# Hand-synchronised fused kernel: two attention layers, a binary-weight conv block with batch norms, and a 4×4 whitening layer

A Trainium2 kernel in raw Bass, reviewed for correctness before it was run.

## The reference

~~~python
import numpy as np
import jax
import jax.numpy as jnp
def _softmax(x, axis=-1):
    return jax.nn.softmax(x, axis=axis)
def _gelu(x):
    return jax.nn.gelu(x, approximate=True)
def _silu(x):
    return jax.nn.silu(x)
def _sigmoid(x):
    return jax.nn.sigmoid(x)
def _layernorm(x, axis=-1, eps=1e-05):
    m = jnp.mean(x, axis=axis, keepdims=True)
    v = jnp.var(x, axis=axis, keepdims=True)
    return (x - m) / jnp.sqrt(v + eps)
def _scatter_add(tgt, idx, src, axis=0):
    return tgt.at[idx].add(src)
def _segment_sum(src, seg, n):
    return jax.ops.segment_sum(src, seg, n)
kernel_name = 'mk_conv_seq_d4_conv_nchw256_r4_f172ab'
def setup_inputs(seed: int=0):
    np.random.seed(seed)
    _w = jnp.asarray
    def _rec_inputs():
        import jax
        import jax.numpy as jnp
        _gk = jax.random.key(seed)
        x = 7.22e-05 + 1 * jax.random.normal(jax.random.fold_in(_gk, 1), (8, 64, 16, 16), jnp.float32)
        return x
    x = _rec_inputs()
    def _L0_conv_setup():
        import jax, jax.numpy as jnp
        import numpy as np
        key = jax.random.key(seed)
        ks = jax.random.split(key, 6)
        B, C, W, H = (8, 64, 16, 16)
        Cq, Cv = (C // 8, C // 2)
        x = jax.random.normal(ks[0], (B, C, W, H), dtype=jnp.float32)
        Wq = jax.random.normal(ks[1], (Cq, C), dtype=jnp.float32) / np.sqrt(C)
        Wk = jax.random.normal(ks[2], (Cq, C), dtype=jnp.float32) / np.sqrt(C)
        Wv = jax.random.normal(ks[3], (Cv, C), dtype=jnp.float32) / np.sqrt(C)
        Wo = jax.random.normal(ks[4], (C, Cv), dtype=jnp.float32) / np.sqrt(Cv)
        gamma = jax.random.normal(ks[5], (1,), dtype=jnp.float32) * 0.1
        return {'x': x, 'Wq': Wq, 'bq': jnp.zeros((Cq,), jnp.float32), 'Wk': Wk, 'bk': jnp.zeros((Cq,), jnp.float32), 'Wv': Wv, 'bv': jnp.zeros((Cv,), jnp.float32), 'Wo': Wo, 'bo': jnp.zeros((C,), jnp.float32), 'gamma': gamma}
    _L0_conv_all = _L0_conv_setup()
    _L0_conv_in = {k: v for k, v in _L0_conv_all.items() if k in ('Wq', 'bq', 'Wk', 'bk', 'Wv', 'bv', 'Wo', 'bo', 'gamma')}
    del _L0_conv_all
    def _L1_conv_setup():
        import jax, jax.numpy as jnp
        import numpy as np
        TEMPERATURE = 1.0
        key = jax.random.key(seed)
        ks = jax.random.split(key, 7)
        B, C, H, W = (4, 64, 16, 16)
        Cqk = C // 8
        s = 0.02
        return {'x': jax.random.normal(ks[0], (B, C, H, W), dtype=jnp.float32), 'Wq': jax.random.normal(ks[1], (Cqk, C), dtype=jnp.float32) * s, 'bq': jax.random.normal(ks[2], (Cqk,), dtype=jnp.float32) * s, 'Wk': jax.random.normal(ks[3], (Cqk, C), dtype=jnp.float32) * s, 'bk': jax.random.normal(ks[4], (Cqk,), dtype=jnp.float32) * s, 'Wv': jax.random.normal(ks[5], (C, C), dtype=jnp.float32) * s, 'bv': jax.random.normal(ks[6], (C,), dtype=jnp.float32) * s}
    _L1_conv_all = _L1_conv_setup()
    _L1_conv_in = {k: v for k, v in _L1_conv_all.items() if k in ('Wq', 'bq', 'Wk', 'bk', 'Wv', 'bv')}
    del _L1_conv_all
    def _L2_conv_setup():
        import jax, jax.numpy as jnp
        import numpy as np
        EPS = 1e-05
        def batch_norm(x, gamma, beta):
            mean = jnp.mean(x, axis=(0, 2, 3), keepdims=True)
            var = jnp.mean((x - mean) ** 2, axis=(0, 2, 3), keepdims=True)
            xhat = (x - mean) * jax.lax.rsqrt(var + EPS)
            return xhat * gamma[None, :, None, None] + beta[None, :, None, None]
        def quantize_w1bit(w):
            E = jax.lax.stop_gradient(jnp.mean(jnp.abs(w)))
            wq = E * jnp.sign(w)
            return w + jax.lax.stop_gradient(wq - w)
        def conv3x3(x, w):
            return jax.lax.conv_general_dilated(x, w, window_strides=(1, 1), padding=((1, 1), (1, 1)), dimension_numbers=('NCHW', 'OIHW', 'NCHW'))
        key = jax.random.key(seed)
        ks = jax.random.split(key, 3)
        B, Cin, Cout, H, W = (32, 64, 64, 56, 56)
        return {'x': jax.random.normal(ks[0], (B, Cin, H, W), jnp.float32), 'gamma0': jnp.ones((Cin,), jnp.float32), 'beta0': jnp.zeros((Cin,), jnp.float32), 'w0': jax.random.normal(ks[1], (Cout, Cin, 3, 3), jnp.float32) * 0.05, 'gamma1': jnp.ones((Cout,), jnp.float32), 'beta1': jnp.zeros((Cout,), jnp.float32), 'w1': jax.random.normal(ks[2], (Cout, Cout, 3, 3), jnp.float32) * 0.05}
    _L2_conv_all = _L2_conv_setup()
    _L2_conv_in = {k: v for k, v in _L2_conv_all.items() if k in ('gamma0', 'beta0', 'w0', 'gamma1', 'beta1', 'w1')}
    del _L2_conv_all
    def _L3_conv_setup():
        import jax, jax.numpy as jnp
        import numpy as np
        EPS = 1e-05
        key = jax.random.key(seed)
        k1, k2, k3 = jax.random.split(key, 3)
        B, C, H, W = (32, 64, 56, 56)
        Cq = C // 4
        x = jax.random.normal(k1, (B, C, H, W), jnp.float32)
        weight = jnp.eye(4, dtype=jnp.float32)[:, :, None] + 0.1 * jax.random.normal(k2, (4, 4, Cq), jnp.float32)
        bias = 0.1 * jax.random.normal(k3, (4, Cq), jnp.float32)
        return {'x': x, 'weight': weight, 'bias': bias}
    _L3_conv_all = _L3_conv_setup()
    _L3_conv_in = {k: v for k, v in _L3_conv_all.items() if k in ('weight', 'bias')}
    del _L3_conv_all
    return {'x': x, 'L0_conv_Wq': _L0_conv_in['Wq'], 'L0_conv_bq': _L0_conv_in['bq'], 'L0_conv_Wk': _L0_conv_in['Wk'], 'L0_conv_bk': _L0_conv_in['bk'], 'L0_conv_Wv': _L0_conv_in['Wv'], 'L0_conv_bv': _L0_conv_in['bv'], 'L0_conv_Wo': _L0_conv_in['Wo'], 'L0_conv_bo': _L0_conv_in['bo'], 'L0_conv_gamma': _L0_conv_in['gamma'], 'L1_conv_Wq': _L1_conv_in['Wq'], 'L1_conv_bq': _L1_conv_in['bq'], 'L1_conv_Wk': _L1_conv_in['Wk'], 'L1_conv_bk': _L1_conv_in['bk'], 'L1_conv_Wv': _L1_conv_in['Wv'], 'L1_conv_bv': _L1_conv_in['bv'], 'L2_conv_gamma0': _L2_conv_in['gamma0'], 'L2_conv_beta0': _L2_conv_in['beta0'], 'L2_conv_w0': _L2_conv_in['w0'], 'L2_conv_gamma1': _L2_conv_in['gamma1'], 'L2_conv_beta1': _L2_conv_in['beta1'], 'L2_conv_w1': _L2_conv_in['w1'], 'L3_conv_weight': _L3_conv_in['weight'], 'L3_conv_bias': _L3_conv_in['bias']}
def reference(x, L0_conv_Wq, L0_conv_bq, L0_conv_Wk, L0_conv_bk, L0_conv_Wv, L0_conv_bv, L0_conv_Wo, L0_conv_bo, L0_conv_gamma, L1_conv_Wq, L1_conv_bq, L1_conv_Wk, L1_conv_bk, L1_conv_Wv, L1_conv_bv, L2_conv_gamma0, L2_conv_beta0, L2_conv_w0, L2_conv_gamma1, L2_conv_beta1, L2_conv_w1, L3_conv_weight, L3_conv_bias):
    import jax
    import jax.numpy as jnp
    def _L0_conv_ref(x, Wq, bq, Wk, bk, Wv, bv, Wo, bo, gamma):
        import jax, jax.numpy as jnp
        import numpy as np
        B, C, W, H = x.shape
        N = W * H
        xf = x.reshape(B, C, N)
        q = jnp.einsum('oc,bcn->bno', Wq, xf) + bq
        k = jnp.einsum('oc,bcn->bon', Wk, xf) + bk[:, None]
        v = jnp.einsum('oc,bcn->bon', Wv, xf) + bv[:, None]
        energy = jnp.einsum('bno,bom->bnm', q, k)
        attn = jax.nn.softmax(energy, axis=-1)
        out = jnp.einsum('bcj,bij->bci', v, attn)
        out = jnp.einsum('oc,bcn->bon', Wo, out) + bo[:, None]
        out = out.reshape(B, C, W, H)
        return gamma * out + x
    def _L1_conv_ref(x, Wq, bq, Wk, bk, Wv, bv):
        import jax, jax.numpy as jnp
        import numpy as np
        TEMPERATURE = 1.0
        B, C, H, W = x.shape
        N = H * W
        xf = x.reshape(B, C, N)
        q = jnp.einsum('oc,bcn->bno', Wq, xf) + bq
        k = jnp.einsum('oc,bcn->bon', Wk, xf) + bk[:, None]
        attn = jax.nn.softmax(jnp.einsum('bno,bom->bnm', q, k), axis=-1)
        v = jnp.einsum('oc,bcn->bon', Wv, xf) + bv[:, None]
        out = jnp.einsum('bcn,bmn->bcm', v, attn).reshape(B, C, H, W)
        return x + out * TEMPERATURE
    def _L2_conv_ref(x, gamma0, beta0, w0, gamma1, beta1, w1):
        import jax, jax.numpy as jnp
        import numpy as np
        EPS = 1e-05
        def batch_norm(x, gamma, beta):
            mean = jnp.mean(x, axis=(0, 2, 3), keepdims=True)
            var = jnp.mean((x - mean) ** 2, axis=(0, 2, 3), keepdims=True)
            xhat = (x - mean) * jax.lax.rsqrt(var + EPS)
            return xhat * gamma[None, :, None, None] + beta[None, :, None, None]
        def quantize_w1bit(w):
            E = jax.lax.stop_gradient(jnp.mean(jnp.abs(w)))
            wq = E * jnp.sign(w)
            return w + jax.lax.stop_gradient(wq - w)
        def conv3x3(x, w):
            return jax.lax.conv_general_dilated(x, w, window_strides=(1, 1), padding=((1, 1), (1, 1)), dimension_numbers=('NCHW', 'OIHW', 'NCHW'))
        out = jax.nn.relu(batch_norm(x, gamma0, beta0))
        shortcut = x
        out = conv3x3(out, quantize_w1bit(w0))
        out = jax.nn.relu(batch_norm(out, gamma1, beta1))
        out = conv3x3(out, quantize_w1bit(w1))
        return out + shortcut
    def _L3_conv_ref(x, weight, bias):
        import jax, jax.numpy as jnp
        import numpy as np
        EPS = 1e-05
        B, C, H, W = x.shape
        Cq = C // 4
        N = B * H * W
        xq = jnp.transpose(x.reshape(B, 4, Cq, H, W), (1, 0, 2, 3, 4))
        mean = xq.mean(axis=(1, 3, 4))
        xc = xq - mean[:, None, :, None, None]
        perm = jnp.transpose(xc, (2, 0, 1, 3, 4)).reshape(Cq, 4, N)
        cov = jnp.einsum('cqn,cpn->cqp', perm, perm) / N
        A = cov + EPS * jnp.eye(4, dtype=x.dtype)
        L = jnp.linalg.cholesky(A)
        U = jnp.swapaxes(L, -1, -2)
        z = jax.scipy.linalg.solve_triangular(U, perm, lower=False)
        z = jnp.transpose(z.reshape(Cq, 4, B, H, W), (1, 2, 0, 3, 4))
        out = jnp.einsum('pqc,qbchw->pbchw', weight, z) + bias[:, None, :, None, None]
        return jnp.transpose(out, (1, 0, 2, 3, 4)).reshape(B, C, H, W)
    def _gn(v, G=32, eps=1e-05):
        B_, C_, H_, W_ = v.shape
        g = v.reshape(B_, G, C_ // G, H_, W_)
        m = jnp.mean(g, axis=(2, 3, 4), keepdims=True)
        s = jnp.var(g, axis=(2, 3, 4), keepdims=True)
        return ((g - m) / jnp.sqrt(s + eps)).reshape(v.shape)
    def _ln_c(v, eps=1e-06):
        m = jnp.mean(v, axis=1, keepdims=True)
        s = jnp.var(v, axis=1, keepdims=True)
        return (v - m) / jnp.sqrt(s + eps)
    def _ln_t(v, eps=1e-05):
        m = jnp.mean(v, axis=-1, keepdims=True)
        s = jnp.var(v, axis=-1, keepdims=True)
        return (v - m) / jnp.sqrt(s + eps)
    def _to_tokens(v):
        B_, C_, H_, W_ = v.shape
        return v.reshape(B_, C_, H_ * W_).transpose(0, 2, 1)
    def _from_tokens(t, like):
        B_, C_, H_, W_ = like.shape
        return t.transpose(0, 2, 1).reshape(B_, C_, H_, W_)
    x = _L0_conv_ref(x, L0_conv_Wq, L0_conv_bq, L0_conv_Wk, L0_conv_bk, L0_conv_Wv, L0_conv_bv, L0_conv_Wo, L0_conv_bo, L0_conv_gamma)
    x = _L1_conv_ref(x, L1_conv_Wq, L1_conv_bq, L1_conv_Wk, L1_conv_bk, L1_conv_Wv, L1_conv_bv)
    x = _L2_conv_ref(x, L2_conv_gamma0, L2_conv_beta0, L2_conv_w0, L2_conv_gamma1, L2_conv_beta1, L2_conv_w1)
    x = _L3_conv_ref(x, L3_conv_weight, L3_conv_bias)
    return x
_drawn_inputs = setup_inputs
def setup_inputs(seed=0):
    import zlib
    import numpy as np
    out = dict(_drawn_inputs(seed))
    spreads = {'L0_conv_bq': (0.0, 0.8),
     'L0_conv_bk': (0.0, 0.8),
     'L0_conv_bv': (0.0, 0.8),
     'L0_conv_bo': (0.0, 0.8),
     'L2_conv_gamma0': (1.0, 0.2),
     'L2_conv_beta0': (0.0, 0.1),
     'L2_conv_gamma1': (1.0, 0.2),
     'L2_conv_beta1': (0.0, 0.1)}
    factors = {'L1_conv_Wq': 8.0,
     'L1_conv_bq': 8.0,
     'L1_conv_Wk': 8.0,
     'L1_conv_bk': 8.0,
     'L1_conv_Wv': 4.996,
     'L1_conv_bv': 8.0}
    for name, (base, spread) in spreads.items():
        noise = np.random.default_rng([zlib.crc32(name.encode()), seed]).standard_normal(out[name].shape)
        drawn = base * np.exp(spread * noise) if base else spread * noise
        out[name] = jnp.asarray(drawn.astype(out[name].dtype))
    for name, factor in factors.items():
        out[name] = (out[name] * factor).astype(out[name].dtype)
    return out
~~~

## The kernel

A first version; none has passed the check yet.

The kernel runs all four layers on one core with all activations resident in SBUF, holding two image groups on the 128 partitions and block-diagonal weights. Attention is software-pipelined over eight (layer, pair) trips: a row maximum is fed back through a spare contraction row, and a ones block next to the values yields the softmax sums. The binary convolutions use exact power-of-two taps on a padded fp16 high/low split of the activations. The last layer forms per-quaternion covariances on TensorE, eliminates an augmented 4×8 system per partition, and applies the result as one final matmul.

~~~python
from contextlib import ExitStack
import concourse.bass as bass
import numpy as np
from concourse import mybir
F32 = mybir.dt.float32
F16 = mybir.dt.float16
BF16 = mybir.dt.bfloat16
U32 = mybir.dt.uint32
ALU = mybir.AluOpType
ACT = mybir.ActivationFunctionType
AX = mybir.AxisListType
P = 128
B, C, H, W = 8, 64, 16, 16
G = 2
PAIRS = B // G
N = H * W
CH = N // P
FREE = PAIRS * N
LAYERS = 2
ITERS = LAYERS * PAIRS
CQ = C // 8
CV = C // 2
AUG = 32
TAPS = 9
WP = W + 2
IMG = (H + 2) * WP
HALF = 512
IMGS = HALF // N
HALVES = FREE // HALF
Q = 4
CJ = C // Q
NTOT = B * N
BN_EPS = 1e-5
FP16_ROOM = 128.0
(P_BQ0, P_BK0, P_BQ1, P_BK1, P_GAMMA, P_BO, P_BV0, P_BV1, P_BNG0, P_BNB0, P_BNG1, P_BNB1,
 P_BIAS3) = range(13)
P_W3 = 13
P_COLS = P_W3 + Q * Q
K_ID = 0
K_AVG = K_ID + P
K_DIF = K_AVG + P
K_REP = K_DIF + P
K_ONES = K_REP + Q * P
K_MASKJ = K_ONES + P
K_MASKF = K_MASKJ + C
K_HOT = K_MASKF + P
K_EPSI = K_HOT + Q
K_MH = K_EPSI + Q * Q
K_COLS = K_MH + 1
A_Q0, A_K0, A_V0, A_O0, A_Q1, A_K1, A_V1 = (P * n for n in range(7))
A_COLS = 7 * P
def constants():
    part = np.arange(P)
    same_c = part[:, None] % C == part[None, :] % C
    same_g = part[:, None] // C == part[None, :] // C
    k = np.zeros((P, K_COLS), np.float32)
    k[:, K_ID:K_ID + P] = np.eye(P)
    k[:, K_AVG:K_AVG + P] = 0.5 * same_c
    k[:, K_DIF:K_DIF + P] = np.where(same_c, np.where(same_g, 0.5, -0.5), 0)
    for q in range(Q):
        k[:C, K_REP + q * P:K_REP + (q + 1) * P] = (
            (part[:C, None] // CJ == q) & (part[:C, None] % CJ == part[None, :] % CJ))
    k[:, K_ONES:K_ONES + P] = 1.0 / (P * C * TAPS)
    k[:, K_MASKJ:K_MASKJ + C] = part[:, None] % CJ == part[None, :C] % CJ
    k[:, K_MASKF:K_MASKF + P] = same_g & (part[:, None] % CJ == part[None, :] % CJ)
    k[:, K_HOT:K_HOT + Q] = (part[:, None] % C) // CJ == np.arange(Q)
    k[:, K_EPSI:K_EPSI + Q * Q] = BN_EPS * np.eye(Q).ravel()
    k[:, K_MH] = -0.5
    return k
def build(nc, x, attn_w, params, consts, conv_w, out):
    with ExitStack() as ctx:
        def sb(name, shape, dt=F32):
            return ctx.enter_context(nc.sbuf_tensor(name, shape, dt))
        def sem(name):
            return ctx.enter_context(nc.semaphore(name))
        xs = [sb(f"x{n}", [P, FREE]) for n in range(LAYERS + 1)]
        aw = sb("aw", [P, A_COLS])
        prm = sb("prm", [P, P_COLS])
        kst = sb("kst", [P, K_COLS])
        cw = [sb(f"cw{n}", [P, TAPS, C]) for n in range(2)]
        wv0 = sb("wv0", [P, P])
        const0 = sb("const0", [P, 1])
        qs = sb("qs", [P, 2, N])
        ks = sb("ks", [P, 2, N])
        vt = sb("vt", [P, 2, CH, 3 * C])
        negmax = sb("negmax", [P, 2, G, CH])
        probs = sb("probs", [P, 2, G, CH, N])
        recip = sb("recip", [P, N])
        mixed = sb("mixed", [P, N])
        stats = [sb(f"stats{n}", [P, 6 * k]) for n, k in ((0, PAIRS), (1, HALVES), (2, HALVES))]
        mv = [sb(f"mv{n}", [P, 2]) for n in range(3)]
        comb = [sb(f"comb{n}", [P, 3]) for n in range(3)]
        var = [sb(f"var{n}", [P, 1]) for n in range(2)]
        rstd = [sb(f"rstd{n}", [P, 1]) for n in range(2)]
        bn_s = [sb(f"bn_s{n}", [P, 1]) for n in range(2)]
        bn_b = [sb(f"bn_b{n}", [P, 1]) for n in range(2)]
        bn_t = [sb(f"bn_t{n}", [P, 8]) for n in range(2)]
        sign = [sb(f"sign{n}", [P, TAPS, C]) for n in range(2)]
        taps = [sb(f"taps{n}", [P, TAPS, P], BF16) for n in range(2)]
        wabs = [sb(f"wabs{n}", [P, 1]) for n in range(2)]
        emean = sb("emean", [P, 2])
        act32 = sb("act32", [P, FREE])
        act_hi = [sb(f"act_hi{n}", [P, PAIRS, H + 2, WP], F16) for n in range(2)]
        act_lo = [sb(f"act_lo{n}", [P, PAIRS, H + 2, WP], F16) for n in range(2)]
        y = sb("y", [P, FREE])
        yc = sb("yc", [P, FREE])
        yt = sb("yt", [P, FREE // P, P])
        gmask = sb("gmask", [C, Q, CJ])
        cov = sb("cov", [C, Q])
        tt = sb("tt", [P, Q, 2 * Q])
        upd = sb("upd", [P, Q, 2 * Q])
        piv = sb("piv", [P, Q])
        prod = sb("prod", [P, Q, Q])
        coef = sb("coef", [P, Q])
        final_w = sb("final_w", [P, G, Q, CJ])
        res = sb("res", [P, FREE])
        banks = [ctx.enter_context(nc.psum_tensor(f"bank{n}", [P, HALF], F32)) for n in range(8)]
        pb_qk, pb_v, pb_neg, pb_pv = banks[0], banks[1], banks[2], banks[3]
        pb_s, pb_t = banks[4:6], banks[6:8]
        pb_conv = [banks[0:2], banks[4:6]]
        pb_small = banks[3]
        pb_e = banks[2]
        pb_yt = [banks[0], banks[1]]
        pb_gram = banks[2]
        pb_out = banks[6:8]
        x_in = [sem(f"x_in{n}") for n in range(PAIRS)]
        aw_in, prm_in, kst_in = sem("aw_in"), sem("prm_in"), sem("kst_in")
        cw_in = [sem(f"cw_in{n}") for n in range(2)]
        ones_set = sem("ones_set")
        pads_set = sem("pads_set")
        wv0_mm, wv0_set = sem("wv0_mm"), sem("wv0_set")
        qk_mm, qk_out = sem("qk_mm"), sem("qk_out")
        v_mm, v_out = sem("v_mm"), sem("v_out")
        s_mm, max_out = sem("s_mm"), sem("max_out")
        neg_mm, neg_out = sem("neg_mm"), sem("neg_out")
        t_mm, exp_out = sem("t_mm"), sem("exp_out")
        pv_mm, pv_read, x_out = sem("pv_mm"), sem("pv_read"), sem("x_out")
        dve_step, w3_set = sem("dve_step"), sem("w3_set")
        sign_out, taps_out = sem("sign_out"), sem("taps_out")
        wabs_out, e_mm, e_out = sem("wabs_out"), sem("e_mm"), sem("e_out")
        bn_v = sem("bn_v")
        comb_mm = sem("comb_mm")
        var_out, rstd_out, bn_out = sem("var_out"), sem("rstd_out"), sem("bn_out")
        act_out, hi_out, lo_out = sem("act_out"), sem("hi_out"), sem("lo_out")
        conv_mm = sem("conv_mm")
        y_out, yc_out = sem("y_out"), sem("yc_out")
        yt_mm, yt_out = sem("yt_mm"), sem("yt_out")
        gram_mm, cov_out, rep_mm = sem("gram_mm"), sem("cov_out"), sem("rep_mm")
        piv_in, piv_out, chol = sem("piv_in"), sem("piv_out"), sem("chol")
        fw_out, fin_mm, res_out, stored = sem("fw_out"), sem("fin_mm"), sem("res_out"), sem("stored")
        block = ctx.enter_context(nc.Block())
        def x_of(i):
            lay, b = divmod(i, PAIRS)
            return xs[lay][:, b * N:(b + 1) * N]
        def wait_x(eng, i):
            if i < PAIRS:
                eng.wait_ge(x_in[i], 16)
            else:
                eng.wait_ge(x_out, i - PAIRS + 1)
        def padded(t, h):
            return t[:, h * IMGS:(h + 1) * IMGS, 1:H + 1, 1:W + 1]
        def imgs(ap):
            return ap.rearrange("p (b r w) -> p b r w", b=IMGS, r=H)
        @block.sync
        def _(sp):
            sp.dma_start(xs[0][:, 0:N], x[:, 0:N]).then_inc(x_in[0], 16)
            for b in range(1, PAIRS):
                sp.dma_start(xs[0][:, b * N:(b + 1) * N], x[:, b * N:(b + 1) * N]).then_inc(x_in[b], 16)
            for n in range(2):
                sp.dma_start(cw[n][:], conv_w[n].rearrange("p (t c) -> p t c", t=TAPS)).then_inc(cw_in[n], 16)
            for k in range(2 * HALVES):
                sp.wait_ge(res_out, k + 1)
                cols = slice(k * N, (k + 1) * N)
                sp.dma_start(out[:, cols], res[:, cols]).then_inc(stored, 16)
            sp.wait_ge(stored, 16 * 2 * HALVES)
        @block.gpsimd
        def _(pool):
            nc.gpsimd.memset(vt[:, :, :, C:2 * C], 1.0).then_inc(ones_set, 1)
            for n in range(2):
                nc.gpsimd.memset(taps[n][:], 0.0).then_inc(pads_set, 1)
                nc.gpsimd.memset(act_hi[n][:], 0.0).then_inc(pads_set, 1)
                nc.gpsimd.memset(act_lo[n][:], 0.0).then_inc(pads_set, 1)
            pool.wait_ge(kst_in, 16)
            mh = kst[:, K_MH:K_MH + 1]
            for n in range(2):
                pool.wait_ge(var_out, n + 1)
                nc.gpsimd.tensor_tensor(rstd[n][:], var[n][:], mh, ALU.pow).then_inc(rstd_out, 1)
            for j in range(Q):
                pool.wait_ge(piv_in, j + 1)
                nc.gpsimd.tensor_tensor(piv[:, j:j + 1], tt[:, j, j:j + 1], mh, ALU.pow).then_inc(piv_out, 1)
        @block.scalar
        def _(act):
            act.dma_start(aw[:, 0:4 * P], attn_w[:, 0:4 * P]).then_inc(aw_in, 16)
            act.dma_start(prm[:], params).then_inc(prm_in, 16)
            act.dma_start(kst[:], consts).then_inc(kst_in, 16)
            act.dma_start(aw[:, 4 * P:], attn_w[:, 4 * P:]).then_inc(aw_in, 16)
            act.wait_ge(prm_in, 16)
            act.wait_ge(wv0_mm, 1)
            nc.scalar.activation(wv0[:], pb_e[:, 0:P], ACT.Identity,
                                 scale=prm[:, P_GAMMA:P_GAMMA + 1]).then_inc(wv0_set, 1)
            def project_out(i):
                act.wait_ge(qk_mm, i + 1)
                if i >= 2:
                    act.wait_ge(t_mm, 2 * (i - 1))
                bq, bk = (P_BQ0, P_BK0) if i < PAIRS else (P_BQ1, P_BK1)
                nc.scalar.activation(qs[:, i % 2, :], pb_qk[:, 0:N], ACT.Identity,
                                     bias=prm[:, bq:bq + 1]).then_inc(qk_out, 1)
                nc.scalar.activation(ks[:, i % 2, :], pb_qk[:, N:2 * N], ACT.Identity,
                                     bias=prm[:, bk:bk + 1]).then_inc(qk_out, 1)
            def exps(i):
                if i >= 2:
                    act.wait_ge(pv_mm, i - 1)
                for g in range(G):
                    act.wait_ge(t_mm, 2 * i + g + 1)
                    nc.scalar.activation(probs[:, i % 2, g], pb_t[g][:].rearrange("p (t n) -> p t n", t=CH),
                                         ACT.Exp).then_inc(exp_out, 1)
            def values_out(i):
                act.wait_ge(v_mm, i + 1)
                if i >= 2:
                    act.wait_ge(pv_mm, i - 1)
                dst = vt[:, i % 2].rearrange("p t (g c) -> p t g c", g=3)[:, :, 0:3:2, :]
                nc.scalar.activation(dst, pb_v[:, 0:CH * P].rearrange("p (t g c) -> p t g c", t=CH, g=G),
                                     ACT.Identity).then_inc(v_out, 1)
            def neg_out_rows(i):
                act.wait_ge(neg_mm, i + 1)
                for g in range(G):
                    row = C * g + AUG
                    nc.scalar.activation(qs[row:row + 1, i % 2, :], pb_neg[0:1, g * N:(g + 1) * N],
                                         ACT.Identity).then_inc(neg_out, 1)
            for i in range(-2, ITERS):
                if i + 2 < ITERS:
                    project_out(i + 2)
                if i >= 0:
                    exps(i)
                if 0 <= i + 1 < ITERS:
                    values_out(i + 1)
                    neg_out_rows(i + 1)
                if i in (0, 1):
                    act.wait_ge(cw_in[i], 16)
                    nc.scalar.activation(sign[i][:], cw[i][:], ACT.Sign).then_inc(sign_out, 1)
            for n in range(2):
                act.wait_ge(bn_out, n + 1)
                for h in range(HALVES):
                    cols = slice(h * HALF, (h + 1) * HALF)
                    src = xs[LAYERS][:, cols] if n == 0 else pb_conv[0][h][:]
                    if n == 1:
                        act.wait_ge(lo_out, h + 1)
                    nc.scalar.activation(act32[:, cols], src, ACT.Relu, scale=bn_s[n][:],
                                         bias=bn_b[n][:]).then_inc(act_out, 1)
            act.wait_ge(yt_mm, 1)
            nc.scalar.activation(yt[:, 0:4, :], pb_yt[0][:].rearrange("p (k c) -> p k c", k=4),
                                 ACT.Identity).then_inc(yt_out, 1)
            for h in range(HALVES):
                act.wait_ge(fin_mm, h + 1)
                for s in range(2):
                    nc.scalar.activation(res[:, h * HALF + s * N:h * HALF + (s + 1) * N],
                                         pb_out[h][:, s * N:(s + 1) * N], ACT.Identity,
                                         bias=prm[:, P_BIAS3:P_BIAS3 + 1]).then_inc(res_out, 1)
        @block.tensor
        def _(pe):
            mm = nc.tensor.matmul
            ident = kst[:, K_ID:K_ID + P]
            pe.wait_ge(aw_in, 32)
            mm(pb_e[:, 0:P], aw[0:C, A_V0:A_V0 + P], aw[0:C, A_O0:A_O0 + P], start=True, stop=True)
            pe.wait_ge(prm_in, 16)
            mm(pb_e[:, P:P + 1], aw[0:C, A_O0:A_O0 + P], prm[0:C, P_BV0:P_BV0 + 1],
               start=True, stop=True).then_inc(wv0_mm, 1)
            def project(i):
                wait_x(pe, i)
                if i >= 1:
                    pe.wait_ge(qk_out, 2 * i)
                q0, k0 = (A_Q0, A_K0) if i < PAIRS else (A_Q1, A_K1)
                mm(pb_qk[:, 0:N], aw[:, q0:q0 + P], x_of(i), start=True, stop=True)
                mm(pb_qk[:, N:2 * N], aw[:, k0:k0 + P], x_of(i), start=True, stop=True).then_inc(qk_mm, 1)
            def values(i):
                wait_x(pe, i)
                if i >= 1:
                    pe.wait_ge(v_out, i)
                if i == 0:
                    pe.wait_ge(wv0_set, 1)
                wv = wv0[:] if i < PAIRS else aw[:, A_V1:A_V1 + P]
                for t in range(CH):
                    last = mm(pb_v[:, t * P:(t + 1) * P], x_of(i)[:, t * P:(t + 1) * P], wv,
                              start=True, stop=True)
                last.then_inc(v_mm, 1)
            def scores(i):
                pe.wait_ge(qk_out, 2 * i + 2)
                for g in range(G):
                    if i >= 1:
                        pe.wait_ge(max_out, 2 * i - 1 + g)
                    rows = slice(C * g, C * (g + 1))
                    for t in range(CH):
                        last = mm(pb_s[g][:, t * N:(t + 1) * N], qs[rows, i % 2, t * P:(t + 1) * P],
                                  ks[rows, i % 2, :], start=True, stop=True)
                    last.then_inc(s_mm, 1)
            def scores_t(i):
                pe.wait_ge(neg_out, 2 * i + 2)
                for g in range(G):
                    if i >= 1:
                        pe.wait_ge(exp_out, 2 * i - 1 + g)
                    rows = slice(C * g, C * (g + 1))
                    for t in range(CH):
                        last = mm(pb_t[g][:, t * N:(t + 1) * N], ks[rows, i % 2, t * P:(t + 1) * P],
                                  qs[rows, i % 2, :], start=True, stop=True)
                    last.then_inc(t_mm, 1)
            def maxima_to_rows(i):
                pe.wait_ge(max_out, 2 * i + 2)
                if i >= 1:
                    pe.wait_ge(neg_out, 2 * i)
                if i == 0:
                    pe.wait_ge(kst_in, 16)
                for g in range(G):
                    for t in range(CH):
                        col = g * N + t * P
                        last = nc.tensor.transpose(pb_neg[0:1, col:col + P], negmax[:, i % 2, g, t:t + 1], ident)
                last.then_inc(neg_mm, 1)
            def mix(i):
                pe.wait_ge(v_out, i + 1)
                if i == 0:
                    pe.wait_ge(ones_set, 1)
                if i >= 1:
                    pe.wait_ge(pv_read, i)
                for g in range(G):
                    pe.wait_ge(exp_out, 2 * i + g + 1)
                    for t in range(CH):
                        last = mm(pb_pv[:, g * N:(g + 1) * N], vt[:, i % 2, t, g * C:g * C + P],
                                  probs[:, i % 2, g, t, :], start=(t == 0), stop=(t == CH - 1))
                last.then_inc(pv_mm, 1)
            for i in range(-2, ITERS):
                if i + 2 < ITERS:
                    project(i + 2)
                if 0 <= i + 1 < ITERS:
                    scores(i + 1)
                if i >= 0:
                    scores_t(i)
                if 0 <= i + 1 < ITERS:
                    values(i + 1)
                    maxima_to_rows(i + 1)
                if i >= 0:
                    mix(i)
            def combine(n):
                mm(pb_small[:, 0:2], kst[:, K_AVG:K_AVG + P], mv[n][:], start=True, stop=True)
                mm(pb_small[:, 2:3], kst[:, K_DIF:K_DIF + P], mv[n][:, 0:1], start=True,
                   stop=True).then_inc(comb_mm, 1)
            pe.wait_ge(wabs_out, 2)
            for n in range(2):
                last = mm(pb_e[:, n:n + 1], kst[:, K_ONES:K_ONES + P], wabs[n][:], start=True, stop=True)
            last.then_inc(e_mm, 1)
            pe.wait_ge(bn_v, 1)
            pe.wait_ge(pv_read, ITERS)
            combine(0)
            for n in range(2):
                pe.wait_ge(taps_out, 2 * n + 2)
                for h in range(HALVES):
                    for part, (src, ready) in enumerate(((act_hi[n], hi_out), (act_lo[n], lo_out))):
                        pe.wait_ge(ready, n * HALVES + h + 1)
                        for k in range(TAPS):
                            dy, dx = divmod(k, 3)
                            last = mm(imgs(pb_conv[n][h][:]), taps[n][:, k, :],
                                      src[:, h * IMGS:(h + 1) * IMGS, dy:dy + H, dx:dx + W],
                                      start=(part == 0 and k == 0), stop=(part == 1 and k == TAPS - 1))
                    last.then_inc(conv_mm, 1)
                if n == 0:
                    pe.wait_ge(bn_v, 2)
                    combine(1)
            pe.wait_ge(bn_v, 3)
            mm(pb_small[:, 0:2], kst[:, K_AVG:K_AVG + P], mv[2][:], start=True, stop=True).then_inc(comb_mm, 1)
            for h in range(2):
                pe.wait_ge(yc_out, h + 1)
                for k in range(4):
                    col = (4 * h + k) * P
                    last = nc.tensor.transpose(pb_yt[h][:, k * P:(k + 1) * P], yc[:, col:col + P], ident)
                last.then_inc(yt_mm, 1)
            pe.wait_ge(yt_out, 2)
            for k in range(FREE // P):
                for g in range(G):
                    z = yt[:, k, g * C:(g + 1) * C]
                    last = mm(pb_gram[0:C, 0:C], z, z, start=(k == 0 and g == 0),
                              stop=(k == FREE // P - 1 and g == G - 1))
            last.then_inc(gram_mm, 1)
            pe.wait_ge(cov_out, 1)
            for q in range(Q):
                last = mm(pb_small[:, 8 + q * Q:8 + (q + 1) * Q], kst[0:C, K_REP + q * P:K_REP + (q + 1) * P],
                          cov[:], start=True, stop=True)
            last.then_inc(rep_mm, 1)
            pe.wait_ge(fw_out, 1)
            for h in range(HALVES):
                mm(pb_out[h][:], final_w[:].rearrange("p g q j -> p (g q j)"),
                   yc[:, h * HALF:(h + 1) * HALF], start=True, stop=True).then_inc(fin_mm, 1)
        @block.vector
        def _(dve):
            ve = nc.vector
            steps = [0]
            def step(ins):
                ins.then_inc(dve_step, 1)
                steps[0] += 1
                dve.wait_ge(dve_step, steps[0])
            dve.wait_ge(prm_in, 16)
            for n, (g_, b_) in enumerate(((P_BNG0, P_BNB0), (P_BNG1, P_BNB1))):
                t = bn_t[n]
                step(ve.tensor_reduce(t[:, 0:1], prm[:, g_:b_ + 1], AX.X, ALU.max, apply_absolute_value=True))
                step(ve.tensor_scalar(t[:, 1:2], t[:, 0:1], 1e-30, 1.0 / FP16_ROOM, ALU.max, ALU.mult))
                step(ve.tensor_scalar(t[:, 2:3].bitcast(U32), t[:, 1:2].bitcast(U32), 0x7F800000, None,
                                      ALU.bitwise_and))
                step(ve.reciprocal(t[:, 3:4], t[:, 2:3]))
                step(ve.tensor_scalar(t[:, 4:6], prm[:, g_:b_ + 1], t[:, 3:4], None, ALU.mult))
            ve.tensor_copy(tt[:, :, Q:2 * Q],
                           prm[:, P_W3:P_W3 + Q * Q].rearrange("p (i r) -> p i r", i=Q)).then_inc(w3_set, 1)
            dve.wait_ge(wv0_set, 1)
            step(ve.tensor_scalar(const0[:], pb_e[:, P:P + 1], prm[:, P_BO:P_BO + 1],
                                  prm[:, P_GAMMA:P_GAMMA + 1], ALU.add, ALU.mult))
            def maxima(i):
                if i >= 2:
                    dve.wait_ge(neg_mm, i - 1)
                for g in range(G):
                    dve.wait_ge(s_mm, 2 * i + g + 1)
                    ve.tensor_reduce(negmax[:, i % 2, g, :], pb_s[g][:].rearrange("p (t n) -> p t n", t=CH),
                                     AX.X, ALU.max, negate=True).then_inc(max_out, 1)
            def normalise(i):
                lay, b = divmod(i, PAIRS)
                dve.wait_ge(pv_mm, i + 1)
                lo, hi = slice(0, C), slice(C, P)
                ve.reciprocal(recip[lo, :], pb_pv[hi, 0:N])
                step(ve.reciprocal(recip[hi, :], pb_pv[lo, N:2 * N]))
                ve.tensor_tensor(mixed[lo, :], pb_pv[lo, 0:N], recip[lo, :], ALU.mult)
                ve.tensor_tensor(mixed[hi, :], pb_pv[hi, N:2 * N], recip[hi, :], ALU.mult).then_inc(pv_read, 1)
                dve.wait_ge(pv_read, i + 1)
                const = const0[:] if lay == 0 else prm[:, P_BV1:P_BV1 + 1]
                cols = slice(b * N, (b + 1) * N)
                ve.scalar_tensor_tensor(xs[lay + 1][:, cols], mixed[:], const, xs[lay][:, cols],
                                        ALU.add, ALU.add).then_inc(x_out, 1)
                if lay == LAYERS - 1:
                    dve.wait_ge(x_out, i + 1)
                    step(ve.bn_stats(stats[0][:, 6 * b:6 * b + 6], xs[LAYERS][:, cols]))
            def conv_weights(n):
                dve.wait_ge(cw_in[n], 16)
                ve.tensor_reduce(wabs[n][:], cw[n][:], AX.XY, ALU.add,
                                 apply_absolute_value=True).then_inc(wabs_out, 1)
                dve.wait_ge(sign_out, n + 1)
                dve.wait_ge(pads_set, 3 * n + 1)
                for g in range(G):
                    rows = slice(g * C, (g + 1) * C)
                    ve.tensor_scalar(taps[n][rows, :, g * C:(g + 1) * C], sign[n][rows], bn_t[n][rows, 2:3],
                                     None, ALU.mult).then_inc(taps_out, 1)
            for i in range(-2, ITERS):
                if 0 <= i + 1 < ITERS:
                    maxima(i + 1)
                if i >= 0:
                    normalise(i)
                if i in (0, 1):
                    conv_weights(i)
            dve.wait_ge(e_mm, 1)
            step(ve.tensor_copy(emean[:], pb_e[:, 0:2]))
            step(ve.tensor_scalar(bn_t[1][:, 4:5], bn_t[1][:, 4:5], emean[:, 0:1], None, ALU.mult))
            step(ve.tensor_tensor(bn_t[1][:, 6:7], emean[:, 0:1], emean[:, 0:1], ALU.mult))
            for n in range(2):
                if n == 1:
                    for h in range(HALVES):
                        dve.wait_ge(conv_mm, h + 1)
                        step(ve.bn_stats(stats[1][:, 6 * h:6 * h + 6], pb_conv[0][h][:]))
                ve.bn_aggr(mv[n][:], stats[n][:]).then_inc(bn_v, 1)
                dve.wait_ge(comb_mm, n + 1)
                t, c = bn_t[n], comb[n]
                step(ve.tensor_copy(c[:], pb_small[:, 0:3]))
                step(ve.scalar_tensor_tensor(var[n][:], c[:, 2:3], c[:, 2:3], c[:, 1:2], ALU.mult, ALU.add))
                factor = 1.0 if n == 0 else t[:, 6:7]
                ve.tensor_scalar(var[n][:], var[n][:], factor, BN_EPS, ALU.mult, ALU.add).then_inc(var_out, 1)
                dve.wait_ge(rstd_out, n + 1)
                step(ve.tensor_tensor(bn_s[n][:], t[:, 4:5], rstd[n][:], ALU.mult))
                ve.scalar_tensor_tensor(bn_b[n][:], c[:, 0:1], bn_s[n][:], t[:, 5:6], ALU.mult, ALU.subtract,
                                        reverse1=True).then_inc(bn_out, 1)
                dve.wait_ge(pads_set, 6)
                for h in range(HALVES):
                    cols = slice(h * HALF, (h + 1) * HALF)
                    dve.wait_ge(act_out, n * HALVES + h + 1)
                    ve.tensor_copy(padded(act_hi[n], h), imgs(act32[:, cols])).then_inc(hi_out, 1)
                    dve.wait_ge(hi_out, n * HALVES + h + 1)
                    ve.tensor_tensor(padded(act_lo[n], h), imgs(act32[:, cols]), padded(act_hi[n], h),
                                     ALU.subtract).then_inc(lo_out, 1)
            for h in range(HALVES):
                cols = slice(h * HALF, (h + 1) * HALF)
                dve.wait_ge(conv_mm, HALVES + h + 1)
                step(ve.scalar_tensor_tensor(y[:, cols], pb_conv[1][h][:], emean[:, 1:2], xs[LAYERS][:, cols],
                                             ALU.mult, ALU.add))
                step(ve.bn_stats(stats[2][:, 6 * h:6 * h + 6], y[:, cols]))
            ve.bn_aggr(mv[2][:], stats[2][:]).then_inc(bn_v, 1)
            dve.wait_ge(comb_mm, 3)
            step(ve.tensor_copy(comb[2][:, 0:2], pb_small[:, 0:2]))
            for h in range(HALVES):
                cols = slice(h * HALF, (h + 1) * HALF)
                ve.tensor_scalar(yc[:, cols], y[:, cols], comb[2][:, 0:1], None, ALU.subtract).then_inc(yc_out, 1)
            dve.wait_ge(yt_mm, 2)
            ve.tensor_copy(yt[:, 4:8, :], pb_yt[1][:].rearrange("p (k c) -> p k c", k=4)).then_inc(yt_out, 1)
            dve.wait_ge(gram_mm, 1)
            step(ve.tensor_tensor(gmask[:].rearrange("p q j -> p (q j)"), pb_gram[0:C, 0:C],
                                  kst[0:C, K_MASKJ:K_MASKJ + C], ALU.mult))
            ve.tensor_reduce(cov[:], gmask[:], AX.X, ALU.add).then_inc(cov_out, 1)
            dve.wait_ge(rep_mm, 1)
            dve.wait_ge(w3_set, 1)
            step(ve.scalar_tensor_tensor(tt[:, :, 0:Q], pb_small[:, 8:8 + Q * Q].rearrange("p (i r) -> p i r", i=Q),
                                         1.0 / NTOT,
                                         kst[:, K_EPSI:K_EPSI + Q * Q].rearrange("p (i r) -> p i r", i=Q),
                                         ALU.mult, ALU.add))
            for j in range(Q):
                ve.engine_nop().then_inc(piv_in, 1)
                dve.wait_ge(piv_out, j + 1)
                step(ve.tensor_scalar(tt[:, j, j:], tt[:, j, j:], piv[:, j:j + 1], None, ALU.mult))
                if j < Q - 1:
                    left, rows = Q - 1 - j, 2 * Q - 1 - j
                    col = tt[:, j:j + 1, j + 1:].to_broadcast([P, left, rows])
                    lij = tt[:, j, j + 1:Q].unsqueeze(2).to_broadcast([P, left, rows])
                    step(ve.tensor_tensor(upd[:, j + 1:, j + 1:], col, lij, ALU.mult))
                    step(ve.tensor_tensor(tt[:, j + 1:, j + 1:], tt[:, j + 1:, j + 1:], upd[:, j + 1:, j + 1:],
                                          ALU.subtract))
            hot = kst[:, K_HOT:K_HOT + Q].unsqueeze(1).to_broadcast([P, Q, Q])
            step(ve.tensor_tensor(prod[:], tt[:, :, Q:2 * Q].rearrange("p i r -> p r i"), hot, ALU.mult))
            step(ve.tensor_reduce(coef[:], prod[:], AX.X, ALU.add))
            spread = coef[:].unsqueeze(1).unsqueeze(3).to_broadcast([P, G, Q, CJ])
            ve.tensor_tensor(final_w[:], kst[:, K_MASKF:K_MASKF + P].rearrange("p (g q j) -> p g q j", g=G, q=Q),
                             spread, ALU.mult).then_inc(fw_out, 1)
def kernel(**inputs):
    import concourse.bacc as bacc
    from concourse.bass_utils import run_bass_kernel_spmd
    a = {name: np.asarray(v) for name, v in inputs.items()}
    def halves(m):
        return np.concatenate([m, m], axis=0)
    def diagonal(m, rows=C):
        out = np.zeros((P, P), m.dtype)
        out[0:m.shape[0], 0:m.shape[1]] = m
        out[rows:rows + m.shape[0], C:C + m.shape[1]] = m
        return out
    x = a["x"].reshape(G, PAIRS, C, N).transpose(0, 2, 1, 3).reshape(P, FREE)
    attn_w = np.concatenate([
        diagonal(a["L0_conv_Wq"].T), diagonal(a["L0_conv_Wk"].T),
        diagonal(a["L0_conv_Wv"], CV), diagonal(a["L0_conv_Wo"].T, CV),
        diagonal(a["L1_conv_Wq"].T), diagonal(a["L1_conv_Wk"].T), diagonal(a["L1_conv_Wv"].T)], axis=1)
    params = np.zeros((P, P_COLS), np.float32)
    for g in range(G):
        row = g * C
        for lay, (pq, pk) in enumerate(((P_BQ0, P_BK0), (P_BQ1, P_BK1))):
            params[row:row + CQ, pq] = a[f"L{lay}_conv_bq"]
            params[row:row + CQ, pk] = a[f"L{lay}_conv_bk"]
            params[row + AUG, pk] = 1.0
        params[g * CV:(g + 1) * CV, P_BV0] = a["L0_conv_bv"]
    params[:, P_GAMMA] = a["L0_conv_gamma"][0]
    for col, name in ((P_BO, "L0_conv_bo"), (P_BV1, "L1_conv_bv"), (P_BNG0, "L2_conv_gamma0"),
                      (P_BNB0, "L2_conv_beta0"), (P_BNG1, "L2_conv_gamma1"), (P_BNB1, "L2_conv_beta1")):
        params[:, col] = halves(a[name])
    params[:, P_BIAS3] = halves(a["L3_conv_bias"].reshape(C))
    w3 = a["L3_conv_weight"].transpose(2, 1, 0).reshape(CJ, Q * Q)
    params[:, P_W3:P_W3 + Q * Q] = np.concatenate([w3] * (G * Q), axis=0)
    conv_w = [halves(a[f"L2_conv_w{n}"].reshape(C, C, TAPS).transpose(1, 2, 0).reshape(C, TAPS * C))
              for n in range(2)]
    nc = bacc.Bacc("TRN2", target_bir_lowering=False, num_devices=1)
    arrays = {"x_in": x, "attn_w": attn_w, "params": params, "consts": constants(),
              "conv_w0": conv_w[0], "conv_w1": conv_w[1]}
    arrays = {name: np.ascontiguousarray(v) for name, v in arrays.items()}
    t = {name: nc.dram_tensor(name, v.shape, mybir.dt.from_np(v.dtype), kind="ExternalInput").ap()
         for name, v in arrays.items()}
    out = nc.dram_tensor("out", (P, FREE), F32, kind="ExternalOutput").ap()
    build(nc, t["x_in"], t["attn_w"], t["params"], t["consts"], [t["conv_w0"], t["conv_w1"]], out)
    r = run_bass_kernel_spmd(nc, [arrays], core_ids=[0])
    got = r.results[0]["out"]
    return got.reshape(G, C, PAIRS, N).transpose(0, 2, 1, 3).reshape(B, C, H, W)
~~~

## The check

The check is the build for the chip, then a run in the instruction-level simulator with its race detector on. The run must end, and the outputs must be finite and agree with the reference within bounds. The ways it can end:

A. it passes
B. a data race: two accesses to the same memory (SBUF, PSUM or DRAM) that nothing orders, a PSUM bank conflict among them
C. a semaphore race: a wait that different increments can meet, or an increment or clear that is not ordered with a wait and can change what the wait sees
D. deadlock or hang: instructions wait on each other for ever, whether the build finds the cycle, the simulator stops, or the run times out
E. NaN or inf turns up in an output or on the way
F. wrong values: finite, but they differ from the reference by more than the check allows
G. a read of memory that was never written or still holds another tile's data, or an access out of bounds
H. the build refuses the kernel: no space, an operand or instruction that the hardware rules do not allow, or a check of the builder such as low-precision accumulation
I. the chip stops the program with an error

## The review, before the run

**Attention loop, slots and counts (ITERS = 8).**
- `qs`/`ks`: `project_out(i)` waits `t_mm >= 2*(i-1)`, the count after `scores_t(i-2)`, the last reader of that slot. `scores` waits `qk_out >= 2i+2`.
- The AUG row is zero during `scores(i)`. It is overwritten only after `neg_mm`, which follows `max_out` and `s_mm` of the same trip. `scores_t` waits `neg_out >= 2i+2`.
- `vt` and `probs`: both writers wait `pv_mm >= i-1`, which is `mix(i-2)`. `negmax`: `neg_mm >= i-1`.
- Banks: `pb_s[g]` waits `max_out >= 2i-1+g`, `pb_t[g]` waits `exp_out >= 2i-1+g`, `pb_pv` waits `pv_read >= i`, and `pb_v` and `pb_neg` follow the same scheme. Each count matches the previous evacuation.
- The two K=64 row tiles write different banks (4/5 and 6/7), so the row-tile collision described in the Trainium skill's PSUM page does not arise.

**Deadlock.** In trip i, ACT's `project_out(i+2)` needs `scores_t(i)`. PE reaches it after `project(i+2)` and `scores(i+1)`, which need only ACT and DVE work of trip i-1. `values_out(i+1)` needs `mix(i-1)`. `conv_weights(1)` needs `sign[1]`, which follows `neg_out_rows(2)`; DVE has already issued `maxima(2)`. There is no cycle. The later chain (`bn_v` 1, 2, 3; `comb_mm` 1, 2, 3; `hi_out`/`lo_out` 1..4; `conv_mm` 1..4) is linear.

**Bank reuse after the loop.**
- Bank 2: ACT then DVE read `pb_e` in sequence through `wv0_set`. The later `e_mm` writes follow `neg_out >= 16`, and `pb_gram` follows the `emean` copy.
- Bank 3: `combine(0)` waits `pv_read` = 8.
- Banks 0/1: `scores(7)` and `mix(7)` waited for the last `qk_out` and `v_out`. `pb_yt` comes after ACT's second Relu pass, transitively.
- Banks 4/5 and 6/7 are likewise drained before reuse.

**Same-engine hazards on DVE.** Read-after-write pairs pass through `step` or an explicit wait. The first `reciprocal` carries no increment, but the next one, on the same in-order engine, does. `xs[1]` read in layer 1 is ordered through `x_out`, PE and `pv_mm`. `act32` reuse waits `lo_out >= h+1`.

**Shared semaphores.** `aw_in` is waited only at 32, `stored` only at 64 and `yt_out` only at 2. Each is the full total, so no subset of increments can meet the wait.

**Uninitialised reads.** Pads and off-diagonal taps are memset (`pads_set` 1, 4 and 6). All 512 columns of `pb_neg` row 0 are written. Both parts of `tt` are filled, and `upd` is read only where it was written.

**Maths.**
- Wv and Wo fold with gamma; `const0` is gamma·(Wo·bv+bo).
- Group variance is the mean variance plus the squared half-difference of means.
- E0 enters the second norm as E² on the variance and E on the scale; E1 enters in `y`.
- Eliminating [A | Wᵀ] leaves L⁻¹Wᵀ, whose transpose is W·U⁻¹, as the reference needs.
- The scaled fp16 values stay near 10³, far below overflow, and the low part restores about 22 bits.

**Doubtful places.**
- ACT writes `vt` groups 0 and 2 (`0:3:2`) without waiting for `ones_set`. Pool's memset covers only the middle group, so the bytes are disjoint; only a detector using bounding ranges would object.
- Builder legality: `ALU.pow` in a Pool `tensor_tensor`, the uint32 mask immediate, bf16 taps against fp16 activations, `reverse1` on `scalar_tensor_tensor`, and `engine_nop` as a signal. Nothing in the rules forbids them. DVE patterns stay within three free dimensions, no instruction takes two PSUM inputs, and no two-SBUF-input instruction crosses quadrants.
- `recip[lo]` reads PSUM partitions 64–127 and writes 0–63. Both starts are legal for 64 rows.

Least trust goes to the pivot handshake (`engine_nop`, Pool `pow`, then DVE scaling). Every earlier `tt` write is waited through `step` before the nop, and `piv_out` is waited before the row is scaled, so it holds.

A 0.70, B 0.06, C 0.02, D 0.02, E 0.02, F 0.06, G 0.02, H 0.09, I 0.01
Forecast: A

## The result

The version passed the check.

## Why

The pass fits the orderings below, read from the code. No run with a part left out is shown, so each slip named here is not run.

**Engine order inside a trip.** On PE, `maxima_to_rows(i + 1)` stands before `mix(i)`. On DVE, `maxima(i + 1)` stands before `normalise(i)`. PE's `pe.wait_ge(max_out, 2 * i + 2)` is therefore met by a reduction that DVE issues before it waits for `pv_mm`. If DVE ran `normalise(i)` first, it would wait for `mix(i)`, while PE, still at `maxima_to_rows(i + 1)`, would wait for the maxima behind it. That would be a deadlock.

**Two-slot buffers.** `project_out(i)` reuses the `qs`/`ks` slot of trip i-2 after `act.wait_ge(t_mm, 2 * (i - 1))`. At i = 2 that is 2, the full count of `scores_t(0)`, the slot's last reader. A wait on `s_mm` instead would let ACT overwrite rows that `scores_t(0)` still reads.

**Softmax maximum.** `params[row + AUG, pk] = 1.0` makes the spare row of `ks` one. The same row of `qs` is zero until `neg_out_rows` fills it. `scores_t` waits `pe.wait_ge(neg_out, 2 * i + 2)`, so it reads both groups' new rows. A count one lower would allow group 1's old row, and the exponent would lose its shift.

**Accumulation in one bank.** `mix` puts two groups in `pb_pv`, with `t` as the inner loop. The Trainium skill's "PSUM — Partial Sum Buffer" says that a starting matmul clears the written-bits of its whole bank in the quadrants it writes, but leaves the data. Group 0 is finished when group 1 starts, so its sums survive. With the loops swapped, group 0's second matmul would overwrite its first half. The convolution gives each half its own bank and one group of 18 matmuls.

**Banks given to a second use.** `pb_small` is `pb_pv`'s bank, and `pe.wait_ge(pv_read, ITERS)` precedes `combine(0)`. That count is 8, so the last normalisation has read the bank. `pb_conv[1]` takes the score banks after `maxima_to_rows(7)` waited for `max_out` 16. `pb_out` takes the transposed-score banks after `mix(7)` waited for `exp_out` 16.

**DVE chains.** Dependent results go through `step`, or through an increment and a wait such as `dve.wait_ge(pv_read, i + 1)`. In the elimination each update ends in a `step` before `ve.engine_nop().then_inc(piv_in, 1)`. Pool therefore reads a finished pivot, and DVE scales the row only after `piv_out`.

**Numbers.** The nonzero taps are ±2^e, exact in bf16. The larger of |gamma| and |beta|, once scaled, is at least 128 and below 256, so fp16 has room, and `act_lo` recovers most of what `act_hi` rounds away. The factor left out of the first convolution returns as E on `bn_t[1][:, 4:5]` and E² on the variance. Forgetting the square would give a wrong second norm while staying finite.

**Not settled.** The size of the error margin is not shown. ACT's first two strided writes to `vt` (trips 0 and 1) are not ordered against Pool's ones memset, and only their disjoint columns keep them apart; later ones follow it through `pv_mm` and the `ones_set` wait in `mix(0)`. The pass shows that this was not refused, not how the detector compares such patterns.

## On a chip

The run was in a simulator, so ScalarE's `Exp` error, Pool's `pow` error and fp32 matmul rounding on silicon remain open. The Trainium skill's "ScalarE: Activation LUTs" reports `exp` measured off by up to 165 units in the last place for inputs in [1,2), and 187 computed from the tables over [-10,10]; for `pow` nothing is shown. The semaphore orderings rest on the code and do not depend on simulator timing.

## The review in hindsight

The forecast was right. What decided it was working through the reuse counts with numbers, for example "`project_out(i)` waits `t_mm >= 2*(i-1)`, the count after `scores_t(i-2)`, the last reader of that slot", and then following every bank into its second use after the loop.

The deadlock paragraph checked ACT's waits with care but left out the tightest order, DVE's `maxima(i + 1)` ahead of `normalise(i)`. It named DVE's order only for `conv_weights(1)`.

It also said nothing of the two accumulation groups sharing `pb_pv`, where the loop order in `mix` is what keeps group 0's sums. Both places are sound in the code, so neither omission changed the result.

The doubts about `pow` on Pool, the uint32 mask and `reverse1` could not be closed by reading. The review left 0.09 on a refused build, and the pass now answers them.

## What to carry to other kernels

In a hand-synchronised pipeline, check the order of calls on each engine as well as the wait counts: a producer must stand before its own engine's wait on anything that depends on it. For every PSUM bank with a second use, find the last reader of the first use and the wait that covers it. Where two accumulation groups share a bank, check that one is finished before the next one starts. Where two DMAs in flight together share a semaphore, wait only for the full total, as `aw_in` does at 32.
